# A change to a kernel

A Trainium2 kernel in raw Bass. Each change is traced through the code before it is run; then its result is given, and at the end why.

## The inputs

The reference program's inputs, by name, type and shape:

~~~text
x: float32 [8, 512, 256]
ctx_1024: float32 [8, 512, 256]
mask_BxS2_bf1: bool [8, 512]
L0_attn_W_q: float32 [256, 256]
L0_attn_W_k: float32 [256, 256]
L0_attn_W_v: float32 [256, 256]
L0_attn_W_g: float32 [256, 256]
L0_attn_W_o: float32 [256, 256]
L0_attn_log_decay: float32 [256]
L0_xattn_Wq: float32 [256, 1024]
L0_xattn_bq: float32 [1024]
L0_xattn_Wk: float32 [256, 1024]
L0_xattn_bk: float32 [1024]
L0_xattn_Wv: float32 [256, 1024]
L0_xattn_bv: float32 [1024]
L0_xattn_Wo: float32 [1024, 256]
L0_xattn_bo: float32 [256]
L0_ffn_fast_b: float32 [16, 16]
L0_ffn_w_fc: float32 [1024, 256]
L0_ffn_w_proj: float32 [256, 1024]
L0_ffn_u: float32 [1024, 16]
L0_ffn_v: float32 [16, 256]
L0_ffn_gate: float32 []
~~~

## The kernel

This version passes the check below. Parts that the changes do not touch are left out, as marked.

~~~python
from contextlib import ExitStack
import concourse.bass as bass
from concourse import mybir
ACT = mybir.ActivationFunctionType
ALU = mybir.AluOpType
AX = mybir.AxisListType
F32 = mybir.dt.float32
F32R = mybir.dt.float32r
F16 = mybir.dt.float16
BF16 = mybir.dt.bfloat16
U8 = mybir.dt.uint8
P = 128
B, T, D = 8, 512, 256
DK = D // P
NT = T // P
CHUNK = 32
HEADS, DH = 16, 64
HD = HEADS * DH
PAIRS = HEADS // 2
HALF = PAIRS // 2
HID = 1024
HK = HID // P
# ... lines 23 to 26 left out
SCALE = DH ** -0.5
def split_matmul(pe, out, terms):
    n = len(terms)
    for i, (lh, ll, rh, rl) in enumerate(terms):
        pe.matmul(out, lh, rh, start=(i == 0), stop=False)
        pe.matmul(out, lh, rl, start=False, stop=False)
        mm = pe.matmul(out, ll, rh, start=False, stop=(i == n - 1))
    return mm
def full_matmul(pe, out, terms):
    for i, (l, r) in enumerate(terms):
        mm = pe.matmul(out, l, r, start=(i == 0), stop=(i == len(terms) - 1))
    return mm
def f32(ap):
    return ap.bitcast(F32)
def batch_cols(dram, b):
    v = dram.rearrange("(k p) (b t) -> b p k t", p=P, t=T)
    if isinstance(b, int):
        return v[b]
    return v[bass.ds(b, 1)].rearrange("b p k t -> (b p) k t")
def row_of(dram, b):
    return dram[b:b + 1, :] if isinstance(b, int) else dram[bass.ds(b, 1), :]
def decoder_layer(nc, a, out):
    x1_dram = nc.dram_tensor("x1_scratch", [D, B * T], F32, kind="Internal").ap()
    y2_dram = nc.dram_tensor("y2_scratch", [D, B * T], F32, kind="Internal").ap()
    with ExitStack() as whole:
        def sb(ctx, name, shape, dt):
            return ctx.enter_context(nc.sbuf_tensor(name, shape, dt))
        def sem(name):
            return whole.enter_context(nc.semaphore(name))
# ... lines 56 to 62 stand in the diff
        c["pscale"] = sb(whole, "pscale", [P, DK], F32)
        c["bq"] = sb(whole, "bq", [P, PAIRS], F32)
        c["bk"] = sb(whole, "bk", [P, PAIRS], F32)
        c["bo"] = sb(whole, "bo", [P, DK], F32)
        c["bv"] = sb(whole, "bv", [P, PAIRS], F32)
        ps = whole.enter_context(nc.psum_tensor("ps", [P, 8, T], F32))
        block = whole.enter_context(nc.Block())
        with ExitStack() as ctx:
            f = FeedForward(ctx, sb, sem, c, ps)
        with ExitStack() as attention:
            for w in ("wq", "wk", "wv"):
                c[w + "_hi"] = sb(attention, w + "_hi", [P, DK, HD], F32R)
                c[w + "_lo"] = sb(attention, w + "_lo", [P, DK, HD], F32R)
            c["raw"] = sb(attention, "raw", [P, 2, DK, T], F32)
            c["wo"] = sb(attention, "wo", [P, PAIRS, D], F32)
            with ExitStack() as ctx:
                la = linear_attention_phase(block, ctx, sb, sem, a, c, ps, x1_dram)
            with ExitStack() as ctx:
                ca = cross_attention_phase(block, ctx, sb, sem, a, c, ps, x1_dram, y2_dram, la, f)
        ffn_phase(block, f, ca, c, sem, y2_dram, out)
class Tail:
    pass
class FeedForward:
    RH = 4
    def __init__(self, ctx, sb, named_sem, c, ps):
        def sem(name):
            return named_sem("c_" + name)
# ... lines 90 to 115 left out
        self.HIDDEN = [ps[:, i, :] for i in (5, 6, 1, 2)]
        self.STAT2_FIRST, self.STAT2, self.STAT3 = ps[:, 2, :], ps[:, 0, :], ps[:, 3, :]
        self.OUT = (ps[:, 4, :], ps[:, 7, :])
# ... lines 119 to 122 left out
    def weights_hi(self, act):
        for k in range(DK):
            act.activation(self.w_hi[:, k], self.c["wfc"][:, k], ACT.Copy).then_inc(self.w_round, 1)
# ... lines 126 to 190 left out
def linear_attention_phase(block, ctx, sb, named_sem, a, c, ps, x1_dram):
    def sem(name):
        return named_sem("a_" + name)
    la = Tail()
# ... lines 195 to 198 left out
    sq = sb(ctx, "sq_a", [P, DK, T], F32)
    og = sq
    tile_sum = sb(ctx, "tile_sum_a", [P, T], F32)
    rs = sb(ctx, "rs_a", [P, T], F32)
    x1 = sb(ctx, "x1_a", [P, DK, T], F32)
    x = sb(ctx, "x_in", [P, 2, DK, T], F32)
    og_hi = sb(ctx, "og_hi", [P, DK, T], F32R)
    og_lo = sb(ctx, "og_lo", [P, DK, T], F32R)
    w_hi, w_lo = {}, {}
    w_hi["WoT"] = sb(ctx, "WoT_l0_hi", [P, DK, D], F32R)
    w_lo["WoT"] = sb(ctx, "WoT_l0_lo", [P, DK, D], F32R)
    y = sb(ctx, "y_a", [P, DK, T], F32)
    est, inv = (sb(ctx, n + "_a", [P, T], F32) for n in ("est", "inv"))
    x_hi = sb(ctx, "x_hi", [P, 2, DK, T], F32R)
    x_lo = sb(ctx, "x_lo", [P, 2, DK, T], F32R)
    qm = sb(ctx, "qm", [P, DK, T], F32)
    gate = sb(ctx, "gate", [P, DK, T], F32)
    v = sb(ctx, "v_tok", [P, NT, D], F32)
    s = sb(ctx, "s_masked", [P, NT, P], F32)
    raw = {w: sb(ctx, w + "_l0", [P, DK, D], F32) for w in ("WvT", "Wq", "Wk", "WgT", "WoT")}
    wv = raw["WvT"]
    for w in ("M", "WgT"):
# ... lines 221 to 227 stand in the diff
    factor = sb(ctx, "factor", [P, P], F32)
    dmask = sb(ctx, "dmask", [P, P], F32)
    wpr = sb(ctx, "wpr_raw", [P, HK, D], F32)
    bT = sb(ctx, "bT", [RANK, RANK], F32)
    vr = sb(ctx, "vr", [RANK, D], F32)
    mid = sb(ctx, "mid", [RANK, D], F32)
    gt = sb(ctx, "gt", [P, 1], F32)
    psc = sb(ctx, "psc", [P, D], F32)
    above = sb(ctx, "above", [P, DK, HID], BF16)
    wabs = c["wfc"]
    qk_in, gate_w_in = sem("qk_in"), sem("gate_w_in")
    consts_in, w_in, vec_in, stage_in = sem("consts_in"), sem("w_in"), sem("vec_in"), sem("stage_in")
    setup, decay_in, sig_done = sem("setup"), sem("decay_in"), sem("sig_done")
    pow_step, m_ps, w_split = sem("pow_step"), sem("m_ps"), sem("w_split")
    stage_split, raw_in = sem("stage_split"), sem("raw_in")
    x_in, x_split = [sem("x_in_even"), sem("x_in_odd")], sem("x_split")
    qm_ps, qm_out, g_ps, g_out = sem("qm_ps"), sem("qm_out"), sem("g_ps"), sem("g_out")
    v_ps, v_out, s_ps, s_out = sem("v_ps"), sem("v_out"), sem("s_ps"), sem("s_out")
    o_ps, gate_used, og_split = sem("o_ps"), sem("gate_used"), sem("og_split")
    y_ps, y_out = sem("y_ps"), sem("y_out")
    y_sum_out, sq_sum_out = sem("y_sum_out"), sem("sq_sum_out")
    mean_ps, dev_out, sq_out, var_ps = sem("mean_ps"), sem("dev_out"), sem("sq_out"), sem("var_ps")
    est_out, rs_out, x1_out, stored = sem("est_out"), sem("rs_out"), sem("x1_out"), sem("stored")
    f_in, f_abs, f_sum = sem("f_in"), sem("f_abs"), sem("f_sum")
    f_mid_ps, f_mid = sem("f_mid_ps"), sem("f_mid")
    f_ps, f_scale, f_low_ps, f_low = sem("f_ps"), sem("f_scale"), sem("f_low_ps"), sem("f_low")
    f_above, f_below, f_step = sem("f_above"), sem("f_below"), sem("f_step")
    STAGED, CHUNKS = ("Wq", "Wk", "Wv"), 2 * DK
    QO, G, VY, S, ST = ps[:, 0:2, :], ps[:, 2:4, :], ps[:, 4:6, :], ps[:, 6, :], ps[:, 7, :]
    @block.sync
    def _(sp):
        def load_weight(w, done):
            sp.dma_start(raw[w][:], a["l0_" + w].rearrange("(k p) n -> p k n", p=P)).then_inc(done, 16)
        load_weight("Wq", qk_in)
        load_weight("Wk", qk_in)
        load_weight("WgT", gate_w_in)
        sp.dma_start(x[:, 0], batch_cols(a["xT"], 0)).then_inc(x_in[0], 16)
# ... lines 265 to 271 stand in the diff
        sp.dma_start(wpr[:], a["wprojT"].rearrange("(k p) n -> p k n", p=P)).then_inc(f_in, 16)
        sp.dma_start(bT[:], a["fast_bT"]).then_inc(f_in, 16)
        sp.dma_start(vr[:], a["v"]).then_inc(f_in, 16)
        sp.dma_start(uT[:], a["uT"]).then_inc(f_in, 16)
        sp.dma_start(gt[:], a["gate"].partition_broadcast(P)).then_inc(f_in, 16)
        sp.dma_start(c["wo"][:], a["Wo"].rearrange("(k p) n -> p k n", p=P)).then_inc(vec_in, 16)
        sp.dma_start(c["bq"][:], a["bq"]).then_inc(vec_in, 16)
        sp.dma_start(c["bk"][:], a["bk"]).then_inc(vec_in, 16)
        sp.dma_start(c["bo"][:], a["bo"]).then_inc(vec_in, 16)
        sp.dma_start(c["bv"][:], a["bv"]).then_inc(vec_in, 16)
        def load_and_store(b, par):
            sp.wait_ge(y_out, 2 * b - 2)
            sp.dma_start(x[:, par], batch_cols(a["xT"], b)).then_inc(x_in[par], 16)
            sp.wait_ge(x1_out, b - 1)
            sp.dma_start(batch_cols(x1_dram, b - 2), x1[:]).then_inc(stored, 16)
        with sp.Fori(2, B - 1, 2) as b:
            load_and_store(b, 0)
            load_and_store(b + 1, 1)
        sp.wait_ge(stage_split, 2 * CHUNKS * len(STAGED))
        sp.dma_start(c["raw"][:, 1], batch_cols(a["cT"], 0)).then_inc(raw_in, 16)
        sp.wait_ge(stored, 16)
        sp.dma_start(c["raw"][:, 0], batch_cols(x1_dram, 0)).then_inc(raw_in, 16)
# ... lines 294 to 297 left out
        la.store_last = store_last
    @block.gpsimd
    def _(pool):
# ... lines 301 to 321 left out
        for k in range(DK):
            rows = slice(k * HK // DK, (k + 1) * HK // DK)
            pool.wait_ge(f_above, DK + k + 1)
            pool.wait_ge(f_below, DK + k + 1)
            pool.tensor_tensor(c["tern"][:, rows], c["tern"][:, rows], wpr[:, rows], ALU.subtract).then_inc(f_step, 1)
    @block.scalar
    def _(act):
        act.wait_ge(setup, 3)
        act.wait_ge(decay_in, 16)
        act.activation(decay[:, 0:1], decay[:, 5:6], ACT.Sigmoid).then_inc(sig_done, 1)
        def front(b):
            act.wait_ge(g_ps, b + 1)
            if not (isinstance(b, int) and b == 0):
                act.wait_ge(gate_used, b)
            act.activation(gate[:], G, ACT.Sigmoid).then_inc(g_out, 1)
            for m in range(DK):
# ... lines 338 to 340 left out
                act.activation(qm[:, m], QO[:, m], ACT.Copy).then_inc(qm_out, 1)
# ... lines 342 to 346 left out
        def values(b):
            for n in range(2):
                act.wait_ge(v_ps, 2 * b + n + 1)
                act.activation(v[:, 2 * n:2 * n + 2], VY[:, n].rearrange("p (t n) -> p t n", n=D),
                               ACT.Copy).then_inc(v_out, 1)
# ... lines 352 to 378 left out
        la.square_last = lambda: square(B - 1)
        la.deviation_last = lambda: deviation(B - 1)
    @block.vector
    def _(dve):
        dve.memset(c["mean_w"][:], 1.0 / D).then_inc(setup, 1)
        dve.memset(c["ones_w"][:], 1.0).then_inc(setup, 1)
        dve.memset(c["eps"][:], EPS).then_inc(setup, 1)
        def split_x(b, par):
            dve.wait_ge(x_in[par], 8 * (b - par) + 16)
            if not (isinstance(b, int) and b < 2):
                dve.wait_ge(qm_ps, 2 * b - 2)
            dve.tensor_copy(x_hi[:, par], x[:, par]).then_inc(x_split, 1)
            dve.wait_ge(x_split, 2 * b + 1)
            dve.tensor_tensor(x_lo[:, par], x[:, par], f32(x_hi[:, par]), ALU.subtract).then_inc(x_split, 1)
        def split_weight(i, w, src):
            dve.tensor_copy(w_hi[w][:], src).then_inc(w_split, 1)
            dve.wait_ge(w_split, 2 * i + 1)
            dve.tensor_tensor(w_lo[w][:], src, f32(w_hi[w][:]), ALU.subtract).then_inc(w_split, 1)
        dve.wait_ge(gate_w_in, 16)
        split_weight(0, "WgT", raw["WgT"][:])
        split_x(0, 0)
        dve.wait_ge(m_ps, 1)
# ... lines 401 to 409 stand in the diff
            dve.tensor_scalar(nbit[:], bits[:, j, :], -1.0, 1.0, ALU.mult, ALU.add).then_inc(pow_step, 1)
            n += 1
            dve.wait_ge(pow_step, n)
            dve.scalar_tensor_tensor(out=factor[:], in0=bits[:, j, :], scalar=decay[:, j:j + 1],
                                     in1=nbit[:], op0=ALU.mult, op1=ALU.add).then_inc(pow_step, 1)
            dve.wait_ge(pow_step, n + 1)
            dve.tensor_tensor(dmask[:], dmask[:], factor[:], ALU.mult).then_inc(pow_step, 1)
            n += 2
            if j < 4:
                dve.tensor_tensor(decay[:, j + 1:j + 2], decay[:, j:j + 1], decay[:, j:j + 1],
                                  ALU.mult).then_inc(pow_step, 1)
                n += 1
        dve.wait_ge(pow_step, n)
        def finish_y(b, par):
            for m in range(DK):
                dve.wait_ge(y_ps, 2 * b + m + 1)
                if m == 0 and not (isinstance(b, int) and b == 0):
                    dve.wait_ge(dev_out, b)
                dve.scalar_tensor_tensor(out=y[:, m], in0=x[:, par, m], scalar=2.0, in1=VY[:, m],
                                         op0=ALU.mult, op1=ALU.add).then_inc(y_out, 1)
            dve.wait_ge(y_out, 2 * b + 2)
# ... lines 431 to 444 left out
        def mask_scores(b):
# ... lines 446 to 448 left out
            dve.tensor_tensor(s[:], S.rearrange("p (t n) -> p t n", n=P),
                              dmask[:].rearrange("p (o n) -> p o n", o=1).to_broadcast([P, NT, P]),
# ... lines 451 to 466 left out
        def gated(b):
# ... lines 468 to 473 left out
            dve.tensor_tensor(og[:], QO, gate[:], ALU.mult).then_inc(gate_used, 1)
            dve.wait_ge(gate_used, b + 1)
# ... lines 476 to 495 left out
        def compare_out(k):
            rows = slice(k * HK // DK, (k + 1) * HK // DK)
            bounds = psc[:].rearrange("p (o n) -> p o n", o=1).to_broadcast([P, HK // DK, D])
            dve.scalar_tensor_tensor(out=c["tern"][:, rows], in0=bounds, scalar=0.5, in1=wpr[:, rows],
                                     op0=ALU.mult, op1=ALU.is_lt).then_inc(f_above, 1)
            dve.wait_ge(f_above, DK + k + 1)
            dve.scalar_tensor_tensor(out=wpr[:, rows], in0=bounds, scalar=-0.5, in1=wpr[:, rows],
# ... lines 503 to 532 left out
        la.normalise = normalise
        la.finish_y_last = lambda: finish_y(B - 1, 1)
# ... lines 535 to 537 left out
        la.deviate_last = deviate_last
    @block.tensor
    def _(pe):
        pe.wait_ge(setup, 2)
        pe.wait_ge(qk_in, 32)
        for m in range(DK):
            mm = full_matmul(pe, ps[:, 0, m * D:(m + 1) * D],
                             [(raw["Wq"][:, k, m * P:(m + 1) * P], raw["Wk"][:, k, :]) for k in range(DK)])
        mm.then_inc(m_ps, 1)
# ... lines 547 to 549 left out
        def queries(b, par):
            if not (isinstance(b, int) and b == 0):
                pe.wait_ge(gate_used, b)
# ... lines 553 to 559 left out
        def gates(b, par):
# ... lines 561 to 563 left out
            for m in range(DK):
                mm = project(G[:, m], "WgT", x_hi[:, par], x_lo[:, par], m)
            mm.then_inc(g_ps, 1)
# ... lines 567 to 574 left out
        def values(b, par, tiles):
# ... lines 576 to 578 left out
            for t in tiles:
                mm = full_matmul(pe, vb[:, t], [(x[:, par, k, t * P:(t + 1) * P], wv[:, k, :]) for k in range(DK)])
                if t % 2:
                    mm.then_inc(v_ps, 1)
        def scores(b, par):
# ... lines 584 to 586 left out
            for t in range(NT):
                tok = slice(t * P, (t + 1) * P)
                mm = full_matmul(pe, S[:, tok], [(x[:, par, k, tok], qm[:, k, tok]) for k in range(DK)])
            mm.then_inc(s_ps, 1)
        def attend(b):
            pe.wait_ge(s_out, b + 1)
            pe.wait_ge(v_out, 2 * b + 2)
            for m in range(DK):
                for t in range(NT):
                    mm = pe.matmul(QO[:, m, t * P:(t + 1) * P], v[:, t, m * P:(m + 1) * P], s[:, t],
                                   start=True, stop=True)
                mm.then_inc(o_ps, 1)
# ... lines 599 to 604 left out
        values(0, 0, range(NT))
        attend(0)
        def step(b, par):
# ... lines 608 to 617 left out
            values(b, par, range(1, NT))
# ... lines 619 to 623 left out
        def scale_means():
# ... lines 625 to 630 left out
            for m in range(DK):
                mm = pe.matmul(S[:, D + 2 * m:D + 2 * m + 2], psc[:, m * P:(m + 1) * P], c["ones_w"][:, 0:2],
                               start=True, stop=True)
            mm.then_inc(f_ps, 1)
        def low_rank(k):
            pe.wait_ge(v_out, 2 * k + 6)
            for n in range(2):
                mm = pe.matmul(VY[:, n], mid[:, k * P:(k + 1) * P], uT[:, n * T:(n + 1) * T], start=True, stop=True)
            mm.then_inc(f_low_ps, 1)
# ... lines 640 to 645 left out
                scale_means()
            if b in (2, 3):
                low_rank(b - 2)
        la.outputs_last = lambda: outputs(B - 1)
        la.mean_last = lambda: mean(B - 1)
        la.variance_last = lambda: variance(B - 1)
    la.raw_in, la.vec_in, la.f_step, la.stored, la.stage_split = raw_in, vec_in, f_step, stored, stage_split
    la.qm_ps, la.g_out, la.s_out, la.gate_used, la.y_out, la.rs_out = qm_ps, g_out, s_out, gate_used, y_out, rs_out
    return la
def cross_attention_phase(block, ctx, sb, named_sem, a, c, ps, x1_dram, y2_dram, la, f):
    def sem(name):
        return named_sem("b_" + name)
    ca = Tail()
    raw_x, raw_c = c["raw"][:, 0], c["raw"][:, 1]
    x_hi, x_lo = (sb(ctx, "bx_" + n, [P, DK, T], F32R) for n in ("hi", "lo"))
    c_hi, c_lo = (sb(ctx, "bc_" + n, [P, DK, T], F32R) for n in ("hi", "lo"))
    att_hi, att_lo = (sb(ctx, "att_" + n, [P, HALF, T], F32R) for n in ("hi", "lo"))
    wo_hi, wo_lo = (sb(ctx, "wo_" + n, [P, PAIRS, D], F32R) for n in ("hi", "lo"))
    y2 = sb(ctx, "y2", [P, DK, T], F32)
    pvc = sb(ctx, "pvc", [P, 2, T], F32)
    recip0 = sb(ctx, "recip0", [P, T], F32)
    acc, acc_lo = sb(ctx, "acc", [P, 2, T], F32), sb(ctx, "acc_lo", [P, 2, T], F16)
# ... lines 668 to 682 stand in the diff
    wo_sum, bo = sb(ctx, "wo_sum", [P, PAIRS], F32), sb(ctx, "bo_centred", [P, DK], F32)
    x_in, ctx_in, mask_in, mcol_in, res_in = (sem(n) for n in ("x_in", "ctx_in", "mask_in", "mcol_in", "res_in"))
    consts, mask_done, mcol_out = sem("consts"), sem("mask_done"), sem("mcol_out")
# ... lines 686 to 692 stand in the diff
    wo_split = sem("wo_split")
    wo_centred, bo_ps, bo_centred = sem("wo_centred"), sem("bo_ps"), sem("bo_centred")
    newton, norm_out, att_hi_out, att_out = sem("newton"), sem("norm_out"), sem("att_hi_out"), sem("att_out")
    v_ps, v_out, o_ps, o_out, stored = sem("v_ps"), sem("v_out"), sem("o_ps"), sem("o_out"), sem("stored")
    OWN = (slice(0, DH), slice(DH, P))
# ... lines 698 to 704 stand in the diff
        return b * PAIRS + p
    @block.sync
    def _(sp):
        def load_masks(b):
            sp.dma_start(mask_u8[:], row_of(a["mask"], b).partition_broadcast(P)).then_inc(mask_in, 16)
            cols = a["mask_cols"][b] if isinstance(b, int) else \
                a["mask_cols"][bass.ds(b, 1)].rearrange("b p k -> (b p) k")
            sp.dma_start(mcol_u8[:], cols).then_inc(mcol_in, 16)
        def next_load(b):
            sp.wait_ge(x_split, b)
            sp.dma_start(raw_x, batch_cols(x1_dram, b)).then_inc(x_in, 16)
            sp.wait_ge(c_split, b)
            sp.dma_start(raw_c, batch_cols(a["cT"], b)).then_inc(ctx_in, 16)
            sp.wait_ge(mask_done, b)
            sp.wait_ge(mcol_out, b)
            load_masks(b)
        def store(b):
            sp.wait_ge(o_out, 4 * b + 4)
            sp.dma_start(batch_cols(y2_dram, b), y2[:]).then_inc(stored, 16)
        def load_residual(b):
            if not (isinstance(b, int) and b == 0):
                sp.wait_ge(stored, 16 * b)
# ... lines 727 to 747 left out
    def _(pool):
        def add_key_tiles(g, kt, first):
            total = acc[:]
            pool.wait_ge(exp_out, 4 * g + kt + 1)
            if kt == 1:
# ... lines 753 to 755 left out
            else:
                pool.wait_ge(acc_out, 3 * g + kt - 1)
                pool.tensor_tensor(total, total, prob[:, kt], ALU.add).then_inc(acc_out, 1)
# ... lines 759 to 771 left out
            pool.tensor_tensor(x_lo[:], raw_x, f32(x_hi[:]), ALU.subtract).then_inc(x_split, 1)
        def split_c(b):
            pool.wait_ge(c_rounded, b + 1)
            pool.tensor_tensor(c_lo[:], raw_c, f32(c_hi[:]), ALU.subtract).then_inc(c_split, 1)
        def split_output_weight():
            pool.wait_ge(wo_centred, 2)
            pool.wait_ge(la.y_out, 2 * B)
            pool.tensor_copy(wo_hi[:], wo[:]).then_inc(wo_split, 1)
            pool.wait_ge(wo_split, 1)
            pool.tensor_tensor(wo_lo[:], wo[:], f32(wo_hi[:]), ALU.subtract).then_inc(wo_split, 1)
        def batch(b, first, last):
            for p in range(PAIRS):
                g = per_pair(b, p)
                add_key_tiles(g, 1, first and p == 0)
                if p == PAIRS - 2 and not last:
                    split_x(b + 1)
                add_key_tiles(g, 2, False)
                add_key_tiles(g, 3, False)
                high_sums(g, first and p == 0)
                low_sums(g)
                if p == PAIRS - 3 and not last:
                    split_c(b + 1)
# ... lines 794 to 800 stand in the diff
        pool.tensor_copy(c_hi[:], raw_c).then_inc(c_rounded, 1)
# ... lines 802 to 807 stand in the diff
            batch(b, False, False)
        batch(B - 1, False, True)
    @block.scalar
    def _(act):
        def exps(b, g, i, first):
            act.wait_ge(st_ps, 4 * g + i + 1)
            if i == 0:
                act.wait_ge(mcol_out, b + 1)
            if not first:
                if i == 0:
                    act.wait_ge(pv_ps, g)
                act.wait_ge(acc_out, 3 * g - 3 + max(i, 1))
            act.activation(prob[:, i].rearrange("p h t -> p (h t)"), SCORE[i % 2].rearrange("p h t -> p (h t)"),
                           ACT.Exp, scale=SCALE, bias=mcol[:, i:i + 1]).then_inc(exp_out, 1)
        def values_copied(g, par, first):
            act.wait_ge(pv_ps, g + 1)
            if not first:
                act.wait_ge(norm_out, g - 1)
            act.activation(pvc[:, par], PV, ACT.Copy).then_inc(pvc_out, 1)
        def reciprocal_estimate(g, first):
            act.wait_ge(den_ps, g + 1)
            if not first:
                act.wait_ge(newton, 2 * g)
            act.activation(recip0[:], DEN, ACT.Ln).then_inc(log_out, 1)
            act.wait_ge(log_out, g + 1)
            act.activation(recip0[:], recip0[:], ACT.Exp, scale=-1.0).then_inc(recip0_out, 1)
        def attended_hi(b, g, p, first):
            act.wait_ge(norm_out, g + 1)
            if p == HALF:
                act.wait_ge(o_ps, 2 * DK * b + DK)
# ... lines 838 to 846 stand in the diff
        def queries_hi(g, p, bank=QUERY):
            act.wait_ge(q_ps, g + 1)
            act.activation(q_hi[:, p % 2], bank, ACT.Identity, bias=c["bq"][:, p:p + 1]).then_inc(q_hi_out, 1)
        def values_out(b, tiles):
            for i in tiles:
                kt, n = divmod(i, 2)
                act.wait_ge(v_ps, 8 * b + i + 1)
                act.activation(v[:, kt, n * T:(n + 1) * T], VAL[i % 2], ACT.Copy).then_inc(v_out, 1)
        def round_x(b):
            act.wait_ge(x_in, 16 * b)
            act.wait_ge(q_ps, PAIRS * b)
            act.activation(x_hi[:], raw_x, ACT.Copy).then_inc(x_rounded, 1)
        def round_c(b):
            act.wait_ge(ctx_in, 16 * b)
            act.wait_ge(k_ps, PAIRS * b)
            act.activation(c_hi[:], raw_c, ACT.Copy).then_inc(c_rounded, 1)
        def batch(b, first, last):
            for p in range(PAIRS):
                g = per_pair(b, p)
                head = first and p == 0
                nxt = not (last and p == PAIRS - 1)
                nxt2 = not (last and p >= PAIRS - 2)
# ... lines 869 to 874 stand in the diff
                    f.norm2_square(act, 0, 0)
                if last and p == PAIRS - 2:
                    f.weights_hi(act)
# ... lines 878 to 885 stand in the diff
                    attended_hi(b, g - 1, p - 1, first)
                elif not first:
                    attended_hi(b - 1, g - 1, PAIRS - 1, False)
                if last and p == PAIRS - 2:
                    f.norm2_root(act, 0, True)
                if nxt2:
                    keys_hi(g + 2, p2)
                    if p == PAIRS - 3 and not last:
                        round_c(b + 1)
                    queries_hi(g + 2, p2)
                if p == PAIRS - 1 and not last:
                    act.wait_ge(pv_ps, PAIRS * (b + 1))
                    values_out(b + 1, range(2 * NT))
        act.wait_ge(la.vec_in, 16 * 5)
        act.wait_ge(la.f_step, 3 * DK + DK)
        for g in range(2):
            keys_hi(g, g, FIRST_KEY[g])
        for g in range(2):
            queries_hi(g, g, FIRST_QUERY[g])
        values_out(0, (0, 1, 2))
        la.square_last()
# ... lines 907 to 913 stand in the diff
        batch(B - 1, False, True)
        def last_reciprocal():
            reciprocal_estimate(PAIRS * B - 1, False)
        def last_attended():
            attended_hi(B - 1, PAIRS * B - 1, PAIRS - 1, False)
        ca.last_reciprocal_estimate, ca.last_attended_hi = last_reciprocal, last_attended
    @block.vector
    def _(dve):
        tiles_scored = dve.alloc_register("tiles_scored")
        def prepare_mask(b, first):
            dve.wait_ge(mask_in, 16 * b + 16)
            if not first:
                dve.wait_ge(nm_out, 8 * PAIRS * b)
            dve.tensor_scalar(mask[:], mask_u8[:], 1.0, -MASKED, ALU.subtract, ALU.mult).then_inc(mask_done, 1)
        def prepare_mask_columns(b, first):
            dve.wait_ge(mcol_in, 16 * b + 16)
            if not first:
                dve.wait_ge(exp_out, 4 * PAIRS * b)
            dve.tensor_scalar(mcol[:], mcol_u8[:], 1.0, -MASKED, ALU.subtract, ALU.mult).then_inc(mcol_out, 1)
        def negated_maxima(b, g, p):
            if p == 0:
                dve.wait_ge(mask_done, b + 1)
            for t in range(NT):
                if isinstance(b, int):
                    dve.wait_ge(smax_ps, NT * g + t + 1)
                else:
                    dve.wait_ge(smax_ps, tiles_scored)
# ... lines 941 to 947 stand in the diff
            dve.wait_ge(newton, 2 * g + 1)
            dve.scalar_tensor_tensor(out=DEN, in0=DEN, scalar=2.0, in1=recip0[:], op0=ALU.subtract,
                                     op1=ALU.mult).then_inc(newton, 1)
        def normalise(g, p):
            dve.wait_ge(newton, 2 * g + 2)
            dve.wait_ge(pvc_out, g + 1)
            dve.scalar_tensor_tensor(out=DEN, in0=pvc[:, p % 2], scalar=-1.0, in1=DEN, op0=ALU.mult,
                                     op1=ALU.mult).then_inc(norm_out, 1)
        def attended_lo(g, p):
            dve.wait_ge(att_hi_out, g + 1)
            dve.scalar_tensor_tensor(out=att_lo[:, p % HALF], in0=DEN, scalar=c["bv"][:, p:p + 1],
                                     in1=f32(att_hi[:, p % HALF]), op0=ALU.add, op1=ALU.subtract).then_inc(att_out, 1)
        def keys_lo(g, p, bank=KEY):
            dve.wait_ge(k_hi_out, g + 1)
            dve.scalar_tensor_tensor(out=k_lo[:, p % 2], in0=bank, scalar=c["bk"][:, p:p + 1],
                                     in1=f32(k_hi[:, p % 2]), op0=ALU.add, op1=ALU.subtract).then_inc(k_lo_out, 1)
        def queries_lo(g, p, bank=QUERY):
            dve.wait_ge(q_hi_out, g + 1)
            dve.scalar_tensor_tensor(out=q_lo[:, p % 2], in0=bank, scalar=c["bq"][:, p:p + 1],
                                     in1=f32(q_hi[:, p % 2]), op0=ALU.add, op1=ALU.subtract).then_inc(q_lo_out, 1)
        def projected_out(b, half, first):
# ... lines 969 to 979 left out
        def batch(b, first, last):
            for p in range(PAIRS):
                g = per_pair(b, p)
                nxt = not (last and p == PAIRS - 1)
# ... lines 984 to 986 left out
                if nxt:
# ... lines 988 to 1026 left out
        dve.tensor_tensor(bo[:], c["bo"][:], ps[:, 1, 0:1].to_broadcast([P, DK]), ALU.subtract).then_inc(bo_centred, 1)
        dve.wait_ge(bo_centred, 1)
        dve.wait_ge(consts, 3)
        negated_maxima(0, 0, 0)
        batch(0, True, False)
        dve.reg_mov(tiles_scored, NT * (per_pair(1, 0) + 1) + 1)
# ... lines 1033 to 1035 left out
        def last_reciprocal():
            reciprocal(PAIRS * B - 1)
            normalise(PAIRS * B - 1, PAIRS - 1)
        ca.last_reciprocal = last_reciprocal
        ca.last_attended_lo = lambda: attended_lo(PAIRS * B - 1, PAIRS - 1)
        ca.last_projected = lambda: projected_out(B - 1, 1, False)
    @block.tensor
    def _(pe):
        def heads(bank, w, r_hi, r_lo, p):
            cols = slice(p * P, (p + 1) * P)
            return split_matmul(pe, bank, [(c[w + "_hi"][:, k, cols], c[w + "_lo"][:, k, cols],
                                            r_hi[:, k], r_lo[:, k]) for k in range(DK)])
        def keys(b, g, p, bank=KEY):
            if p == 0:
                pe.wait_ge(c_split, b + 1)
            heads(bank, "wk", c_hi, c_lo, p).then_inc(k_ps, 1)
        def queries(b, g, p, bank=QUERY):
            if p == 0:
                pe.wait_ge(x_split, b + 1)
            heads(bank, "wq", x_hi, x_lo, p).then_inc(q_ps, 1)
        def key_scores(g, p, kt):
            par, cols, banks = p % 2, slice(kt * P, (kt + 1) * P), SCORE[kt % 2]
# ... lines 1058 to 1080 stand in the diff
                    pe.wait_ge(exp_out, 4 * g + 3)
                for h in range(2):
                    cols = slice((2 * p + h) * DH, (2 * p + h + 1) * DH)
                    mm = pe.matmul(PV[OWN[h], :], v[:, kt, cols], prob[:, kt, h, :],
                                   start=(kt == 0), stop=(kt == NT - 1))
            if tiles[-1] == NT - 1:
                mm.then_inc(pv_ps, 1)
        def sums(g):
            for n, part in enumerate((acc_hi, acc_lo)):
                pe.wait_ge((sum_hi_out, sum_lo_out)[n], (2 * g + 2, g + 1)[n])
                for h in range(2):
                    mm = pe.matmul(DEN[OWN[h], :], ones_h[:], part[:, h, :], start=(n == 0), stop=(n == 1))
            mm.then_inc(den_ps, 1)
        def values(b, tiles):
            for i in tiles:
                kt, n = divmod(i, 2)
                if i >= 2:
                    pe.wait_ge(v_out, 8 * b + i - 1)
                split_matmul(pe, VAL[i % 2], [
                    (c_hi[:, k, kt * P:(kt + 1) * P], c_lo[:, k, kt * P:(kt + 1) * P],
                     c["wv_hi"][:, k, n * T:(n + 1) * T], c["wv_lo"][:, k, n * T:(n + 1) * T])
                    for k in range(DK)]).then_inc(v_ps, 1)
        def project(b, half, first):
# ... lines 1104 to 1106 left out
            for m in range(DK):
                cols = slice(m * P, (m + 1) * P)
                for i in range(HALF):
# ... lines 1110 to 1114 left out
                    mm = pe.matmul(OUT[m], wo_hi[:, p, cols], att_lo[:, i], start=False, stop=(i == HALF - 1))
                mm.then_inc(o_ps, 1)
        def batch(b, first, last):
            for p in range(PAIRS):
                g = per_pair(b, p)
                head = first and p == 0
                nxt = not (last and p == PAIRS - 1)
# ... lines 1122 to 1126 left out
                if nxt:
# ... lines 1128 to 1140 left out
                key_scores(g, p, 1)
                if nxt:
                    pe.wait_ge(q_lo_out, g + 2)
                    if p == 1 and not first:
                        pe.wait_ge(o_out, 2 * DK * b)
                    if p == HALF + 1:
                        pe.wait_ge(o_out, 2 * DK * b + DK)
                    max_scores(g + 1, pn, 1)
                pe.wait_ge(exp_out, 4 * g + 1)
                key_scores(g, p, 2)
                if nxt:
                    pe.wait_ge(nm_out, 8 * g + 10)
                    max_scores(g + 1, pn, 2)
                pe.wait_ge(exp_out, 4 * g + 2)
                key_scores(g, p, 3)
                if nxt:
                    pe.wait_ge(nm_out, 8 * g + 12)
                    max_scores(g + 1, pn, 3)
                weighted_values(g, p, (0, 1))
                pe.wait_ge(exp_out, 4 * g + 4)
                if not head:
                    sums(g - 1)
# ... lines 1163 to 1170 stand in the diff
                    queries(b2, g + 2, p2)
                if p == 0 and not first:
                    project(b - 1, 1, False)
                if p == HALF:
                    project(b, 0, first)
                if p == PAIRS - 1 and not last:
                    values(b + 1, range(2 * NT))
        pe.wait_ge(la.stage_split, 2 * 2 * DK * 3)
        pe.wait_ge(la.g_out, B)
        for g in range(2):
            keys(0, g, g, FIRST_KEY[g])
        la.outputs_last()
        pe.wait_ge(la.s_out, B)
        for g in range(2):
            queries(0, g, g, FIRST_QUERY[g])
        pe.wait_ge(la.vec_in, 16 * 5)
        for m in range(DK):
            mm = pe.matmul(ps[:, 1, 0:1], c["mean_w"][:], c["bo"][:, m:m + 1], start=(m == 0), stop=(m == DK - 1))
        mm.then_inc(bo_ps, 1)
        pe.wait_ge(la.y_out, 2 * B)
        values(0, (0, 1))
        la.mean_last()
        values(0, (2, 3, 4))
        la.variance_last()
        values(0, (5, 6, 7))
        pe.wait_ge(v_out, 8)
        pe.wait_ge(q_lo_out, 2)
        pe.wait_ge(k_lo_out, 2)
        for t in range(NT):
            if t == 1:
                pe.wait_ge(la.rs_out, 2 * B - 1)
            if t > 1:
                pe.wait_ge(nm_out, 2 * t - 2)
# ... lines 1204 to 1210 stand in the diff
        batch(B - 1, False, True)
        def last_sums():
            pe.wait_ge(att_out, PAIRS * B - 1)
            sums(PAIRS * B - 1)
        ca.last_sums = last_sums
        ca.last_project = lambda: project(B - 1, 1, False)
    ca.acc_out, ca.pvc_out, ca.o_out, ca.stored, ca.exp_out = acc_out, pvc_out, o_out, stored, exp_out
    return ca
def ffn_phase(block, f, ca, c, named_sem, y2_dram, out):
    def sem(name):
        return named_sem("c_" + name)
    mean3_ps, dev3_out, sq3_out, var3_ps = sem("mean3_ps"), sem("dev3_out"), sem("sq3_out"), sem("var3_ps")
    est3_out, rs3_out, x3_out = sem("est3_out"), sem("rs3_out"), sem("x3_out")
    y3_sum_out, sq3_sum_out = sem("y3_sum_out"), sem("sq3_sum_out")
    pscale, RH, HIDDEN, OUT, STAT2, STAT3 = c["pscale"], f.RH, f.HIDDEN, f.OUT, f.STAT2, f.STAT3
    r, rr, h_hi, h_lo = f.r, f.rr, f.h_hi, f.h_lo
    y3, dev3, sq3, x3, y3_sum, sq3_sum = f.y3, f.dev3, f.sq3, f.x3, f.y3_sum, f.sq3_sum
    @block.sync
    def _(sp):
        def load(b):
            sp.wait_ge(f.x2_out, b - 1)
            sp.wait_ge(ca.stored, 16 * b + 16)
# ... lines 1233 to 1371 left out
    def _(pe):
# ... lines 1373 to 1392 left out
        def project(b, m, tiles):
            for k in tiles:
# ... lines 1395 to 1397 left out
                mm = pe.matmul(OUT[m], w, h_lo[:, k, :], start=False, stop=(k == HK - 1))
            if tiles[-1] == HK - 1:
                mm.then_inc(f.p_ps, 1)
# ... lines 1401 to 1438 left out
        var3(B - 1)
def kernel(**inputs):
    import numpy as np
    import concourse.bacc as bacc
    from concourse.bass_utils import run_bass_kernel_spmd
    i = {k: np.asarray(v) for k, v in inputs.items()}
    def columns(v):
        return v.reshape(-1, P).T
    key, query = np.arange(P)[:, None], np.arange(P)[None, :]
    diff = query - key
    seen = (diff >= 0) & (key // CHUNK == query // CHUNK)
    bits = np.stack([((diff >> j) & 1) * seen for j in range(5)] + [seen], 1).astype(np.float32)
    arrays = {
        "xT": i["x"].reshape(B * T, D).T, "cT": i["ctx_1024"].reshape(B * T, D).T,
        "mask": i["mask_BxS2_bf1"].view(np.uint8),
        "mask_cols": i["mask_BxS2_bf1"].view(np.uint8).reshape(B, NT, P).transpose(0, 2, 1),
        "l0_Wq": i["L0_attn_W_q"], "l0_Wk": i["L0_attn_W_k"], "l0_WvT": i["L0_attn_W_v"].T,
        "l0_WgT": i["L0_attn_W_g"].T, "l0_WoT": i["L0_attn_W_o"].T,
        "log_decay": i["L0_attn_log_decay"].reshape(1, D),
        "Wq": i["L0_xattn_Wq"], "Wk": i["L0_xattn_Wk"], "Wv": i["L0_xattn_Wv"], "Wo": i["L0_xattn_Wo"],
        "bq": columns(i["L0_xattn_bq"]), "bk": columns(i["L0_xattn_bk"]), "bo": columns(i["L0_xattn_bo"]),
# ... lines 1460 to 1466 stand in the diff
    for name, v in arrays.items():
        v = np.ascontiguousarray(v)
        sent[f"in_{name}"] = v
        aps[name] = nc.dram_tensor(f"in_{name}", v.shape, mybir.dt.from_np(v.dtype), kind="ExternalInput").ap()
    out = nc.dram_tensor("outT", (D, B * T), F32, kind="ExternalOutput").ap()
    decoder_layer(nc, aps, out)
    got = run_bass_kernel_spmd(nc, [sent], core_ids=[0]).results[0]["outT"]
    return got.T.reshape(B, T, D)
~~~

## The check

Each version is built for the chip and then run in the instruction-level simulator with its race detector on. The run must end, and the outputs must be finite and agree with the reference within bounds. A version can fail by a data race, a semaphore race, a deadlock, NaN or inf, wrong values, a read of memory that it has not written, or a refusal by the build. The simulator fills memory that was never written with NaN and refuses most reads of bytes that still belong to an earlier tile.

## Change 1, to the kernel above

~~~diff
--- before.py
+++ after.py
@@ -56,7 +56,6 @@
         c = {}
         c["mean_w"] = sb(whole, "mean_w", [P, P], F32)
         c["ones_w"] = sb(whole, "ones_w", [P, P], F32)
-        c["ident"] = sb(whole, "ident", [P, P], F32R)
         c["eps"] = sb(whole, "eps", [P, 1], F32)
         c["wfc"] = sb(whole, "wfc", [P, DK, HID], F32)
         c["tern"] = sb(whole, "tern", [P, HK, D], BF16)
@@ -221,7 +220,6 @@
         w_hi[w] = sb(ctx, w + "_l0_hi", [P, DK, D], F32R)
         w_lo[w] = sb(ctx, w + "_l0_lo", [P, DK, D], F32R)
     stage = c["raw"][:].rearrange("p k i t -> p k (i t)")
-    ident_f = sb(ctx, "ident_f", [P, P], F32)
     bits = sb(ctx, "bits", [P, 6, P], F32)
     nbit = sb(ctx, "nbit", [P, P], F32)
     decay = sb(ctx, "decay", [P, 6], F32)
@@ -265,7 +263,6 @@
         sp.dma_start(decay[:, 5:6], a["log_decay"][:, 0:1].partition_broadcast(P)).then_inc(decay_in, 16)
         load_weight("WoT", w_in)
         load_weight("WvT", w_in)
-        sp.dma_start(ident_f[:], a["ident"]).then_inc(consts_in, 16)
         sp.dma_start(bits[:], a["bits"]).then_inc(consts_in, 16)
         sp.dma_start(x[:, 1], batch_cols(a["xT"], 1)).then_inc(x_in[1], 16)
         sp.dma_start(wfc[:], a["wfcT"].rearrange("(k p) n -> p k n", p=P)).then_inc(f_in, 16)
@@ -401,9 +398,8 @@
         split_weight(1, "M", ps[:, 0, :].rearrange("p (k n) -> p k n", k=DK))
         dve.wait_ge(w_in, 32)
         split_weight(2, "WoT", raw["WoT"][:])
-        dve.wait_ge(consts_in, 32)
+        dve.wait_ge(consts_in, 16)
         dve.wait_ge(sig_done, 1)
-        dve.tensor_copy(c["ident"][:], ident_f[:]).then_inc(setup, 1)
         dve.tensor_copy(dmask[:], bits[:, 5, :]).then_inc(pow_step, 1)
         n = 1
         for j in range(5):
@@ -668,15 +664,16 @@
     acc_hi = sb(ctx, "acc_hi", [P, 2, T], F16)
     prob = sb(ctx, "prob", [P, NT, 2, T], F32)
     junk = sb(ctx, "junk", [P, 2, 2, T], BF16)
-    shift = sb(ctx, "shift", [P, T], F32R)
-    sb(ctx, "spare", [P, DK, T], F32)
+    shift = sb(ctx, "shift", [P, 2, T], F32R)
+    sb(ctx, "spare", [P, T + 2 * P], F32)
     v = sb(ctx, "v_b", [P, NT, HD], F32)
     q_hi, q_lo, k_hi, k_lo = (sb(ctx, n, [P, 2, T], F32R) for n in ("q_hi", "q_lo", "k_hi", "k_lo"))
     mask_u8 = sb(ctx, "mask_u8", [P, T], U8)
     mask = sb(ctx, "mask", [P, T], F32)
     mcol_u8 = sb(ctx, "mcol_u8", [P, NT], U8)
     mcol = sb(ctx, "mcol", [P, NT], F32)
-    nmx = sb(ctx, "nmx", [P, NT, P], F32R)
+    sb(ctx, "spare_end", [P, NT, P - 4], F32)
+    nmx = sb(ctx, "nmx", [P, 2, 2, NT], F32R)
     ones_r = sb(ctx, "ones_r", [P, P], F32R)
     ones_h = sb(ctx, "ones_h", [P, DH], F16)
     wo = c["wo"]
@@ -686,7 +683,7 @@
     x_rounded, x_split, c_rounded, c_split = sem("x_rounded"), sem("x_split"), sem("c_rounded"), sem("c_split")
     q_ps, q_hi_out, q_lo_out = sem("q_ps"), sem("q_hi_out"), sem("q_lo_out")
     k_ps, k_hi_out, k_lo_out = sem("k_ps"), sem("k_hi_out"), sem("k_lo_out")
-    smax_ps, nm_out, row_ps, row_out = sem("smax_ps"), sem("nm_out"), sem("row_ps"), sem("row_out")
+    smax_ps, nm_out, row_in = sem("smax_ps"), sem("nm_out"), [sem("row_in_even"), sem("row_in_odd")]
     st_ps, exp_out, pv_ps, pvc_out, acc_out = sem("st_ps"), sem("exp_out"), sem("pv_ps"), sem("pvc_out"), sem("acc_out")
     sum_hi_out, sum_lo_out = sem("sum_hi_out"), sem("sum_lo_out")
     den_ps, log_out, recip0_out = sem("den_ps"), sem("log_out"), sem("recip0_out")
@@ -698,7 +695,7 @@
     SCORE = (ps[:, 0:2, :], ps[:, 2:4, :])
     SMAX = (ps[:, 4:6, :], ps[:, 6:8, :])
     FIRST_KEY, FIRST_QUERY = (ps[:, 2, :], ps[:, 3, :]), (ps[:, 6, :], ps[:, 0, :])
-    PV, ROW, KEY, QUERY, DEN = ps[:, 0, :], ps[:, 1, :], ps[:, 2, :], ps[:, 6, :], ps[:, 3, :]
+    PV, KEY, QUERY, DEN = ps[:, 0, :], ps[:, 2, :], ps[:, 6, :], ps[:, 3, :]
     VAL = (ps[:, 4, :], ps[:, 5, :])
     OUT = (ps[:, 4, :], ps[:, 7, :])
     def per_pair(b, p):
@@ -794,7 +791,6 @@
                 if last and p == PAIRS - 2:
                     pool.wait_ge(q_ps, PAIRS * B)
                     f.ternary(pool)
-        pool.memset(f32(nmx[:]), 0.0).then_inc(consts, 1)
         pool.memset(f32(ones_r[:]), 1.0).then_inc(consts, 1)
         pool.memset(ones_h[:], 1.0).then_inc(consts, 1)
         pool.wait_ge(la.raw_in, 32)
@@ -802,6 +798,8 @@
         split_c(0)
         pool.tensor_copy(x_hi[:], raw_x).then_inc(x_rounded, 1)
         split_x(0)
+        pool.wait_ge(la.gate_used, B)
+        pool.memset(f32(shift[:]), 0.0).then_inc(consts, 1)
         split_output_weight()
         batch(0, True, False)
         with pool.Fori(1, B - 1) as b:
@@ -838,9 +836,11 @@
             if p == 0 and not first:
                 act.wait_ge(o_ps, 2 * DK * b)
             act.activation(att_hi[:, p % HALF], DEN, ACT.Identity, bias=c["bv"][:, p:p + 1]).then_inc(att_hi_out, 1)
-        def shift_row(g):
-            act.wait_ge(row_ps, g + 1)
-            act.activation(shift[:], ROW, ACT.Copy).then_inc(row_out, 1)
+        def maxima_to_rows(g, p):
+            act.wait_ge(nm_out, 8 * g + 8)
+            for h in range(2):
+                act.dma_start(f32(shift[h * DH:h * DH + 1, p % 2]),
+                              f32(nmx[:, p % 2, h])).then_inc(row_in[p % 2], 16)
         def keys_hi(g, p, bank=KEY):
             act.wait_ge(k_ps, g + 1)
             act.activation(k_hi[:, p % 2], bank, ACT.Identity, bias=c["bk"][:, p:p + 1]).then_inc(k_hi_out, 1)
@@ -869,6 +869,8 @@
                 p2 = (p + 2) % PAIRS
                 for i in range(NT):
                     exps(b, g, i, head)
+                if nxt:
+                    maxima_to_rows(g + 1, (p + 1) % PAIRS)
                 if p == PAIRS - 2 and not last:
                     round_x(b + 1)
                 if last and p == HALF - 2:
@@ -878,8 +880,6 @@
                 if not head:
                     reciprocal_estimate(g - 1, first and p == 1)
                 values_copied(g, p % 2, first and p < 2)
-                if nxt:
-                    shift_row(g + 1)
                 if first and p == 1:
                     act.wait_ge(la.stored, 16 * B)
                 if p > 0:
@@ -907,7 +907,8 @@
         values_out(0, (3, 4, 5))
         la.deviation_last()
         values_out(0, (6, 7))
-        shift_row(0)
+        act.wait_ge(consts, 3)
+        maxima_to_rows(0, 0)
         batch(0, True, False)
         with act.Fori(1, B - 1) as b:
             batch(b, False, False)
@@ -941,7 +942,7 @@
                     dve.reg_add(tiles_scored, tiles_scored, 1)
                 for h in range(2):
                     dve.tensor_tensor_reduce(junk[:, t % 2, h], SMAX[t % 2][:, h], mask[:], -1.0, -LOWEST, ALU.add,
-                                             ALU.min, nmx[:, t, h * DH:h * DH + 1]).then_inc(nm_out, 1)
+                                             ALU.min, nmx[:, p % 2, h, t:t + 1]).then_inc(nm_out, 1)
         def reciprocal(g):
             dve.wait_ge(recip0_out, g + 1)
             dve.tensor_tensor(DEN, DEN, recip0[:], ALU.mult).then_inc(newton, 1)
@@ -1058,23 +1059,20 @@
             if kt == 0:
                 pe.wait_ge(k_lo_out, g + 1)
                 pe.wait_ge(q_lo_out, g + 1)
-                pe.wait_ge(row_out, g + 1)
             for n, (l, r) in enumerate(((k_hi, q_hi), (k_lo, q_hi), (k_hi, q_lo))):
                 for h in range(2):
                     pe.matmul(banks[:, h], l[OWN[h], par, cols], r[OWN[h], par], start=(n == 0), stop=False)
+            if kt == 0:
+                pe.wait_ge(row_in[par], 16 * (g - par) + 32)
             for h in range(2):
-                mm = pe.matmul(banks[:, h], ones_r[OWN[h], :], shift[OWN[h], :], start=False, stop=True)
+                rows = shift[OWN[h], par].rearrange("d (q t) -> d t q", t=NT)
+                mm = pe.matmul(banks[:, h], ones_r[OWN[h], :], rows, start=False, stop=True)
             mm.then_inc(st_ps, 1)
         def max_scores(g, p, t):
             par, toks = p % 2, slice(t * P, (t + 1) * P)
             for h in range(2):
                 mm = pe.matmul(SMAX[t % 2][:, h], q_hi[OWN[h], par, toks], k_hi[OWN[h], par], start=True, stop=True)
             mm.then_inc(smax_ps, 1)
-        def maxima_to_row(g):
-            pe.wait_ge(nm_out, 8 * g + 8)
-            for t in range(NT):
-                mm = pe.matmul(ROW[:, t * P:(t + 1) * P], nmx[:, t, :], c["ident"][:], start=True, stop=True)
-            mm.then_inc(row_ps, 1)
         def weighted_values(g, p, tiles):
             for kt in tiles:
                 if kt == 0:
@@ -1163,8 +1161,6 @@
                 weighted_values(g, p, (2, 3))
                 if last and p == PAIRS - 2:
                     f.var2_first(pe)
-                if nxt:
-                    maxima_to_row(g + 1)
                 if nxt2:
                     b2 = b if p < PAIRS - 2 else b + 1
                     keys(b2, g + 2, p2)
@@ -1204,7 +1200,6 @@
             max_scores(0, 0, t)
         pe.wait_ge(consts, 3)
         pe.wait_ge(bo_centred, 1)
-        maxima_to_row(0)
         batch(0, True, False)
         with pe.Fori(1, B - 1) as b:
             batch(b, False, False)
@@ -1460,7 +1455,7 @@
         "bv": columns(i["L0_xattn_bv"]),
         "fast_bT": i["L0_ffn_fast_b"].T, "wfcT": i["L0_ffn_w_fc"].T, "wprojT": i["L0_ffn_w_proj"].T,
         "uT": i["L0_ffn_u"].T, "v": i["L0_ffn_v"], "gate": i["L0_ffn_gate"].reshape(1, 1),
-        "ident": np.eye(P, dtype=np.float32), "bits": bits,
+        "bits": bits,
     }
     nc = bacc.Bacc("TRN2", target_bir_lowering=False, num_devices=1)
     sent, aps = {}, {}
~~~

### Trace

1. Hunks in order.
- `ident`, `ident_f` and their load go; `consts_in` is awaited at 16 instead of 32; one `setup` increment goes.
- `shift` becomes [P, 2, T]; `spare` shrinks; `spare_end` is added; `nmx` becomes [P, 2, 2, NT].
- `row_ps`/`row_out` are replaced by `row_in[2]`; ROW (bank 1) goes.
- The pool memset of `nmx` goes; a memset of `shift` is added behind `la.gate_used >= B`.
- ACT: `shift_row` is replaced by `maxima_to_rows`, two DMAs, issued right after the exps; the prologue gains `consts >= 3`.
- DVE: the reduce now lands in `nmx[:, p % 2, h, t:t + 1]`.
- PE: the `row_out` wait leaves `key_scores`, a `row_in` wait enters after the score matmuls, `rows` is a strided view, and `maxima_to_row` goes with its `nm_out >= 8 * g + 8` wait.

2. Setup counts. Bits are the only DMA left on `consts_in`, giving 16. The memsets give `setup` 3, and the printed waits ask for 2 and 3. `consts` still has three increments (ones_r, ones_h, shift), and the waits at 3 match.

3. Space. `ident` frees 512 B per partition. `shift` grows 2048 B, `spare` drops from 4096 to 3072 B, and `nmx` plus `spare_end` are 64 + 1984 = 2048 B, as before. The net is +512 B; the total cannot be formed from the printed lines.

4. Does the row layout match? The source `nmx[:, par, h]` is [128, 4], walked q then t, and the target is 512 elements of one partition, so element 4q + t holds query t*128 + q. `"d (q t) -> d t q"` puts it at column t*128 + q of the bank. The values agree. Partition 0 and partition 64 hold the rows; the other 63 rows of each head half are zero from the memset. Both DMA sides are float32 views, so no cast is asked of the ACT queue, which matters because the Trainium skill's DMA page reserves casts for GpSimd. Each element is its own 4-byte descriptor, 512 in all, far below the limit.

5. Row counts. Each g adds 2 * 16 = 32 to its parity's semaphore. g = 0 waits 32; g = 1 waits 16*0 + 32 = 32; g = 2 waits 64; g = 63 waits 16*62 + 32 = 1024 = 32 * 32. Could g+2's increments meet g's wait? They are issued after `nm_out` for g+2, whose `max_scores` follows `key_scores(g+1, ...)` on PE, which itself follows the wait for g. The same chain keeps `nmx` of one parity from being rewritten while its DMA reads. `shift` of parity g: the DMA for g+2 needs the maxima of g+2, whose scores are issued in batch g+1 on PE, where `key_scores(g+1, p, 1)` precedes `max_scores(g+2, pn, 1)`. `key_scores(g, ., 3)` came earlier, and `exp_out` of g gives its completion. The buffer is free.

6. Does the moved ACT wait deadlock? `maxima_to_rows(g+1)` needs `nm_out >= 8g + 16` before ACT reaches `reciprocal_estimate(g-1)`. DVE would have to be stuck on that reciprocal first. PE issues `max_scores(g+1, pn, 3)` only after `nm_out >= 8g + 12`, ahead of `sums(g - 1)`, so DVE must already enter `negated_maxima` of g+1 before `reciprocal(g-1)`; that function runs all four t in one piece. All four score tiles need only exps of g, already issued. There is no cycle.

7. Waits carried by the removed `maxima_to_row(g + 1)`. It waited `nm_out >= 8(g+1) + 8 = 8g + 16`, that is, all eight reductions of pair g+1 finished, and it stood before `keys(b2, g + 2, p2)` and `queries(b2, g + 2, p2)`. What did that protect? `SMAX = (ps[:, 4:6, :], ps[:, 6:8, :])`, so t = 3 uses banks 6 and 7. `QUERY` is `ps[:, 6, :]`. `queries(g+2)` writes bank 6, while DVE's t = 3 reduce reads `SMAX[1][:, 0]`, which is bank 6.

8. Is another wait on PE equivalent? Batch g = 0: PE waits `nm_out >= 12` (t = 0, 1 of pair 1), then runs `max_scores(1, 1, 3)` into banks 6 and 7. That wait covers the earlier occupant of those banks, t = 1, but not t = 3. Then come `weighted_values` (`exp_out >= 3`), `exp_out >= 4`, more weighted values, `keys(0, 2, 2)` (its only wait is at p == 0), then `queries(0, 2, 2)` (likewise). DVE's t = 3 reduction raises `nm_out` from 14 to 16, and nothing here asks for more than 12.

9. Could it come through another engine? `exp_out >= 4g + 4` comes from ACT's exps, which wait on `st_ps`, `mcol_out`, `pv_ps` and `acc_out` only; ACT's own wait for 8g + 16 stands after those exps. `sums(g - 1)` asks for Pool sums of the previous pair, and is skipped at g = 0. A middle batch, g = 10, has `nm_out >= 92` before `max_scores(11, 3)`, and 96 is needed before `queries(12)`; no printed PE line between them supplies it. Every line from `max_scores(g + 1, pn, 3)` to `queries` is printed. With p2 = 0 the `x_split`/`c_split` waits concern the inputs, but pairs such as g = 0 do not have even those.

10. So PE may write bank 6 while DVE reads the same partitions. The PSUM page of the Trainium skill says two engines on one bank and quadrant at once is a collision, and tells authors to semaphore-guard PSUM by bank and quadrant. The time between may be long, but nothing orders the two accesses.

11. The removed `row_out >= g + 1`. It stood before all of `key_scores(g, p, 0)` and implied that ACT had passed `values_copied(g - 1)`, which reads PV in bank 0. The new `row_in` wait stands after the first six matmuls into banks 0 and 1, and the DMAs are now issued before `values_copied(g - 1)`. `k_lo_out` and `q_lo_out` for g were met in the pair before. This is a second possible PE-against-ACT conflict on bank 0, unless an omitted line of the PE batch waits on `pvc_out`; the lines are left out, so it is not counted on.

12. Weighing. The layout, the semaphore counts and the queue order hold. The bank 6 pair is unordered already in the first batch, with its whole span printed; bank 0 is a likely second. Deadlock and wrong values found no support. A detector of unordered accesses is forecast to report a race between the `queries` matmul and the t = 3 reduction, or the bank 0 pair if that is seen first. The remaining doubt is whether the build accepts the reshaping DMA and the strided row operand.

Verdict before the run: it fails with a data race (chance of passing: 10 in 100).

### Result

The version failed with a data race.

~~~text
PsumBankConflict: PSUM bank conflict (core 0): PE WRITE(ps) and the earlier DVE READ(ps) both use PSUM bank 6, partitions 0-31, and nothing orders them: the earlier instruction is DVE instruction #195 and engine PE is only synchronized with DVE instructions through #190.
Prior Instruction I-3059 : DVE TENSOR_TENSOR_REDUCE_ADD_MIN wait:S[b_smax_ps]>=8 out=[dt.bfloat16@junk_set+1024:[[2048, 128], [1, 512]], dt.float32r@nmx_set+11:[[16, 128], [1, 1]]] in=[dt.float32@ps_set+3072:[[4096, 128], [1, 512]], dt.float32@mask_set:[[512, 128], [1, 512]], 300000000000000000000000000000000000000, -1] isa_opcode=174 verify=True op_name=TENSOR_TENSOR_REDUCE_ADD_MIN rd1_en=True subdim=0 shape=CustomDveShape.TTSS imm2=0.0 row=1 perf_max=0 stateful=False 
Current Instruction I-4018 :  PE Matmult out=[dt.float32@ps_set+3072:[[4096, 128], [1, 512]]] in=[dt.float32r@bx_hi_set:[[1024, 128], [1, 512]], dt.float32r@wq_hi_set+256:[[2048, 128], [1, 128]]] start_tensor_calc=True stop_tensor_calc=False tile_size=(128, 128) tile_position=(0, 0) 
~~~

## Trying a fix

Steps 7 to 9 found this: PE matmul I-4018 is `queries` writing bank 6 while DVE I-3059 reads it. PE has DVE #190, not #195. The `nm_out` wait must return where `maxima_to_row` stood. Step 11's bank 0 needs `pvc_out`; the prologue's `nm_out` wait returns too.

~~~diff
--- before.py
+++ after.py
@@ -1060,4 +1060,6 @@
                 pe.wait_ge(k_lo_out, g + 1)
                 pe.wait_ge(q_lo_out, g + 1)
+                if not (isinstance(g, int) and g == 0):
+                    pe.wait_ge(pvc_out, g)
             for n, (l, r) in enumerate(((k_hi, q_hi), (k_lo, q_hi), (k_hi, q_lo))):
                 for h in range(2):
@@ -1162,4 +1164,6 @@
                 if last and p == PAIRS - 2:
                     f.var2_first(pe)
+                if nxt:
+                    pe.wait_ge(nm_out, 8 * g + 16)
                 if nxt2:
                     b2 = b if p < PAIRS - 2 else b + 1
@@ -1201,4 +1205,5 @@
         pe.wait_ge(consts, 3)
         pe.wait_ge(bo_centred, 1)
+        pe.wait_ge(nm_out, 8)
         batch(0, True, False)
         with pe.Fori(1, B - 1) as b:
~~~

All eight reductions of pair g + 1 now finish before `keys` or `queries` runs, and the copy of PV finishes before bank 0 is overwritten. The three waits stand where the working kernel had equal or stronger ones, so a deadlock is unlikely. What may still fail lies behind the first message: moved buffers that overlap left-out feed-forward tiles, or the row DMAs in later batches. Chance of passing: 77 in 100.

The patched version passed the check.

The pass confirms the patched version as a whole; it was not run on a chip. The bank 6 wait cures the reported fault. The other two were never tested alone and may add more order than needed. "needs `pvc_out`" guesses at left-out PE lines: no run showed bank 0 unordered. If no left-out line orders `key_scores(g, p, 0)` after `values_copied(g - 1)`, that wait is needed, since one writes bank 0 while the other reads it; if one does, it is redundant. The prologue wait asks for the same count that ACT already awaits before it issues the first row DMAs, so it adds order only for PE work before the first `row_in` wait. The bank 6 wait need not stand exactly where `maxima_to_row` stood: `keys` writes bank 2, so for the reported pair any place after `max_scores(g + 1, pn, 3)` and before `queries` would do.

## Why change 1 failed

The Trainium skill's PSUM page decides it: engines sharing a bank and quadrant need a semaphore between them. `maxima_to_row(g + 1)` supplied it, and its wait went with the function. On a chip (not run), overlap raises `PSUM_COLLISION` and corrupts the reading; a late reduction would also read projections as scores.

The trace in hindsight. Steps 7 to 9 decided it, and they hold.

Step 4 is false in "Each element is its own 4-byte descriptor, 512 in all": `nmx[:, p % 2, h]` holds four contiguous float32 per partition, so the source has 128 runs of 16 bytes.

Step 6 is false in "All four score tiles need only exps of g": before `max_scores(g + 1, pn, 1)` the printed PE batch also waits for `q_lo_out` at g + 2 and, at p = 1 of a later batch and at p = HALF + 1, for `o_out`. The step also leaned on unprinted parts of the PE and DVE batches.

Step 12's "bank 0 is a likely second" was not borne out by any run. It rests on step 11, which said that it depended on left-out lines. The patched version orders that pair itself, so its pass does not test the claim.

The pass settles, for the checker, the doubts over deadlock, the space total, the reshaping DMA and the strided row operand.

To carry over. When a change deletes a semaphore wait, alone or with a block of work, list the PSUM banks and quadrants that later instructions on that queue use. Check that a remaining wait, direct or through another engine, covers every earlier access by another engine to the same bank and quadrant, not just that of an earlier tile.
